# A change to a kernel

A Trainium2 kernel in Tile. Each change is traced through the code before it is run; then its result is given, and at the end why.

## The inputs

From the reference program:

~~~python
kernel_name = 'mk_conv_preact_d4_conv_nchw128_c5f77c'
~~~

The reference program's inputs, by name, type and shape:

~~~text
x: float32 [8, 128, 56, 56]
L0_conv_W_qkv: float32 [128, 384]
L0_conv_b_qkv: float32 [384]
L0_conv_lepe_w: float32 [128, 1, 3, 3]
L0_conv_lepe_b: float32 [128]
L0_conv_W_o: float32 [128, 128]
L0_conv_b_o: float32 [128]
L1_conv_gamma: float32 [128]
L1_conv_beta: float32 [128]
L1_conv_w_in: float32 [256, 128]
L1_conv_b_in: float32 [256]
L1_conv_w_ih: float32 [512, 256]
L1_conv_b_ih: float32 [512]
L1_conv_w_hh: float32 [512, 512]
L1_conv_b_hh: float32 [512]
L1_conv_w_out: float32 [128, 512]
L1_conv_b_out: float32 [128]
L2_conv_w3: float32 [128, 128, 3, 3]
L2_conv_w1: float32 [128, 128]
L2_conv_b: float32 [128, 128]
L3_conv_w1: float32 [128, 128, 3, 3]
L3_conv_w2: float32 [128, 128, 3, 3]
L3_conv_gamma1: float32 [128]
L3_conv_beta1: float32 [128]
L3_conv_mean1: float32 [128]
L3_conv_var1: float32 [128]
L3_conv_gamma2: float32 [128]
L3_conv_beta2: float32 [128]
L3_conv_mean2: float32 [128]
L3_conv_var2: float32 [128]
~~~

## The kernel

This version passes the check below. Parts that the changes do not touch are left out, as marked.

~~~python
import itertools
from contextlib import ExitStack
import numpy as np
import concourse.bass as bass
import concourse.tile as tile
from concourse import mybir
from concourse._compat import with_exitstack
F32 = mybir.dt.float32
I32 = mybir.dt.int32
U32 = mybir.dt.uint32
AF = mybir.ActivationFunctionType
ALU = mybir.AluOpType
AX = mybir.AxisListType
PSUM = bass.MemoryType.PSUM
P = 128
B = 8
HW = 56
NPX = HW * HW
NW = 7
WS = 8
NWIN = NW * NW
WPX = WS * WS
BLK = NW * WPX
NBLK = NPX // BLK
TOPK = 4
QSCALE = 128.0 ** -0.5
RIN, RH = 256, 512
# ... lines 28 to 30 left out
NCH = 21
TC = 150
LEAD = NCH * TC - NPX
WARM = 64
CL = P // 4
SEAM = 4e-6
@with_exitstack
def conv_stack_kernel(ctx: ExitStack, tc: tile.TileContext, a: dict, out: bass.AP):
    nc = tc.nc
    const = ctx.enter_context(tc.tile_pool(name="const", bufs=1))
    xpool = ctx.enter_context(tc.tile_pool(name="x", bufs=1))
    small = ctx.enter_context(tc.tile_pool(name="small", bufs=2))
    dram = ctx.enter_context(tc.tile_pool(name="dram", bufs=1, space=bass.MemoryType.DRAM))
    X = xpool.tile([P, B, NPX], F32, name="X")
    xkeep = dram.tile([B, P, NPX], F32, name="xkeep")
    def load_const(name, shape, pool=None):
        t = (pool or const).tile(shape, F32, name=f"c_{name}", tag=f"c_{name}")
        nc.scalar.dma_start(t, a[name])
        return t
    for b in range(2):
        nc.sync.dma_start(X[:, b, :], a["x"][b])
    gavg = load_const("gavg", [P, P])
    for b in range(2, B):
        nc.sync.dma_start(X[:, b, :], a["x"][b])
# ... lines 55 to 57 left out
    def inv_std(var, n, name):
        sd = small.tile([P, n], F32, name=f"sd_{name}", tag=f"sd{n}")
        nc.scalar.activation(sd, var, AF.Sqrt, bias=eps)
        r = small.tile([P, n], F32, name=f"r_{name}", tag=f"r{n}")
        nc.vector.reciprocal(r, sd)
        return sd, r
    def channel_stats(b, mv, name):
        st = small.tile([P, NBLK, 6], F32, name=f"st_{name}", tag="st")
        for i in range(NBLK):
            nc.vector.bn_stats(st[:, i, :], X[:, b, i * BLK : (i + 1) * BLK])
        nc.vector.bn_aggr(mv, st.rearrange("p i s -> p (i s)"))
    def group_stats(mean, var, n, psum, tag, name):
        pm = psum.tile([P, n], F32, name=f"pm_{name}", tag=tag)
        nc.tensor.matmul(pm, gavg, mean, start=True, stop=True)
        gm = small.tile([P, n], F32, name=f"gm_{name}", tag=f"gm{n}")
        nc.vector.tensor_copy(gm, pm)
        d = small.tile([P, n], F32, name=f"d_{name}", tag=f"d{n}")
        nc.vector.tensor_sub(d, mean, gm)
        e = small.tile([P, n], F32, name=f"e_{name}", tag=f"e{n}")
        nc.vector.tensor_mul(e, d, d)
        nc.vector.tensor_add(e, e, var)
        pv = psum.tile([P, n], F32, name=f"pv_{name}", tag=tag)
        nc.tensor.matmul(pv, gavg, e, start=True, stop=True)
        return gm, d, pv
    def group_norm(b, psum, tag, name, mv=None):
        if mv is None:
            mv = small.tile([P, 2], F32, name=f"mv_{name}", tag="mv")
            channel_stats(b, mv, name)
        gm, _, pv = group_stats(mv[:, 0:1], mv[:, 1:2], 1, psum, tag, name)
        _, r = inv_std(pv, 1, name)
        return gm, r
    with ExitStack() as l0:
        c0 = l0.enter_context(tc.tile_pool(name="c0", bufs=1))
# ... lines 91 to 102 stand in the diff
        wo = c0.tile([P, P], F32, name="wo")
        nc.scalar.dma_start(wo, a["L0_conv_W_o"])
        bqkv = c0.tile([P, 3], F32, name="bqkv")
        nc.scalar.dma_start(bqkv, a["L0_conv_b_qkv"].rearrange("(c p) -> p c", p=P))
        bv_row = c0.tile([P, P], F32, name="bv_row")
        nc.scalar.dma_start(
            bv_row, a["L0_conv_b_qkv"][2 * P : 3 * P].rearrange("(o c) -> o c", o=1).broadcast_to((P, P))
        )
        wlep = c0.tile([3 * CL, 3, 4, CL], F32, name="wlep")
        nc.scalar.dma_start(wlep, a["lepe_d"])
        lb = c0.tile([P, 1], F32, name="lb")
        nc.scalar.dma_start(lb, a["L0_conv_lepe_b"].rearrange("(p o) -> p o", o=1))
        bo = c0.tile([P, 1], F32, name="bo")
        nc.scalar.dma_start(bo, a["L0_conv_b_o"].rearrange("(p o) -> p o", o=1))
        bqs = c0.tile([P, 1], F32, name="bqs")
        nc.vector.tensor_scalar(bqs, bqkv[:, 0:1], QSCALE, None, ALU.mult)
        vimg = [dram.tile([P, PW, PW], F32, name=f"vimg{i}", tag=f"vimg{i}") for i in range(2)]
        vpix = [dram.tile([NWIN + 1, WPX, P], F32, name=f"vpix{i}", tag=f"vpix{i}") for i in range(2)]
        zero = c0.tile([P, 2, PW], F32, name="zero")
        nc.gpsimd.memset(zero, 0.0)
        vrow = []
        for i in range(2):
            nc.sync.dma_start(vimg[i][:, 0:PW:PW - 1, :], zero)
            t = c0.tile([P, WS, PW], F32, name=f"vrow{i}", tag=f"vrow{i}")
            nc.gpsimd.memset(t[:, :, 0:PW:PW - 1], 0.0)
            vrow.append(t)
        w3 = const.tile([3 * CL, 3, 4, CL], F32, name="w3")
        nc.scalar.dma_start(w3, a["w3_c"])
        m1 = c0.tile([P, P], F32, name="m1")
# ... lines 132 to 134 left out
        bmat = c0.tile([P, P], F32, name="bmat")
        nc.scalar.dma_start(bmat, a["L2_conv_b"])
        bsum = const.tile([P, 1], F32, name="bsum")
        nc.vector.tensor_reduce(bsum, bmat, AX.X, ALU.add)
# ... lines 139 to 144 left out
        for n in ("1", "2"):
            ga, be, me, va = (vec3(x + n) for x in ("gamma", "beta", "mean", "var"))
            _, s = inv_std(va, 1, f"l3_{n}")
            sc = const.tile([P, 1], F32, name=f"bns{n}", tag=f"bns{n}")
            nc.vector.tensor_mul(sc, s, ga)
            sh = const.tile([P, 1], F32, name=f"bnh{n}", tag=f"bnh{n}")
            nc.vector.tensor_mul(sh, me, sc)
            nc.vector.tensor_sub(sh, be, sh)
# ... lines 153 to 173 stand in the diff
                    nc.vector.bn_aggr(mv, stt.rearrange("p i s -> p (i s)"))
            def mean_mm():
# ... lines 176 to 182 stand in the diff
                st["e"] = small.tile([P, 1], F32, name=f"e0_{b}", tag="e0")
                nc.vector.tensor_mul(st["e"], d, d)
                nc.vector.tensor_add(st["e"], st["e"], mv[:, 1:2])
            def var_mm():
# ... lines 187 to 194 stand in the diff
            def normal(i):
                if i == 0:
                    invert()
                wins = slice(i * NW, (i + 1) * NW)
                nc.vector.tensor_scalar(
                    xw[:, wins, :].rearrange("p j (u v) -> p j u v", v=WS),
                    X[:, b, i * BLK : (i + 1) * BLK].rearrange("p (u j v) -> p j u v", u=WS, v=WS),
                    st["gm"], st["r"], ALU.subtract, ALU.mult,
                )
                nc.vector.tensor_reduce(xm[:, wins], xw[:, wins, :], AX.X, ALU.add)
            def keys_mm(i):
                st["pk", i] = psum(b, [P, BLK], f"pk_{b}_{i}")
                nc.tensor.matmul(
                    st["pk", i], wqkv[:, P : 2 * P], xwf[:, i * BLK : (i + 1) * BLK], start=True, stop=True
                )
            def keys_end(i):
                nc.vector.tensor_scalar(
                    kT[:, i * NW : (i + 1) * NW, :].rearrange("p w x -> p (w x)"), st["pk", i],
                    bqkv[:, 1:2], None, ALU.add,
                )
            def image_mm(i):
                st["pv", i] = psum(b, [P, BLK], f"pvt_{b}_{i}")
                nc.tensor.matmul(
                    st["pv", i], wqkv[:, 2 * P :], xwf[:, i * BLK : (i + 1) * BLK], start=True, stop=True
                )
            def image_end(i):
                t = vrow[i % 2]
                nc.scalar.activation(
                    t[:, :, 1 : 1 + HW].rearrange("p u (j v) -> p j u v", v=WS),
                    st["pv", i].rearrange("p (j u v) -> p j u v", u=WS, v=WS),
                    AF.Identity, bias=bqkv[:, 2:3],
                )
                nc.sync.dma_start(vimg[b % 2][:, 1 + i * WS : 1 + (i + 1) * WS, :], t)
            def pixels_mm(n):
                st["vp", n] = psum(b, [P, 4, P], f"pvp_{b}_{n}")
                for w in range(min(8, NWIN - 8 * n)):
                    h = (w % 2) * WPX
                    nc.tensor.matmul(
                        st["vp", n][h : h + WPX, w // 2, :], xw[:, 8 * n + w, :], wqkv[:, 2 * P :],
                        start=True, stop=True,
                    )
            def pixels_end(n):
                w0, pv = 8 * n, st["vp", n]
                t = strip.tile([P, 4, P], F32, name=f"vp_{b}_{n}", tag="vp")
                if n < NW - 1:
                    nc.vector.tensor_tensor(
                        t, pv, bv_row.rearrange("p (o c) -> p o c", o=1).broadcast_to((P, 4, P)), ALU.add
                    )
                    nc.sync.dma_start(
                        vpix[b % 2][w0 : w0 + 8].rearrange("(n h) x c -> (h x) n c", h=2), t
                    )
                else:
                    nc.vector.tensor_tensor(t[:WPX, 0, :], pv[:WPX, 0, :], bv_row[:WPX, :], ALU.add)
                    nc.sync.dma_start(vpix[b % 2][w0], t[:WPX, 0, :])
            def means_mm():
                st["pw"] = psum(b, [P, 2, NWIN], f"pw_{b}")
                for s in range(2):
                    nc.tensor.matmul(st["pw"][:, s], wqkv[:, s * P : (s + 1) * P], xm, start=True, stop=True)
            def means_end():
                st["qk"] = []
                for s, (mul, bias) in enumerate(((QSCALE / WPX, bqs), (1.0 / WPX, bqkv[:, 1:2]))):
                    t = samp.tile([P, NWIN], F32, name=f"qkw_{b}_{s}", tag=f"qkw{s}", bufs=1)
                    nc.vector.tensor_scalar(t, st["pw"][:, s], mul, bias, ALU.mult, ALU.add)
                    st["qk"].append(t)
            def route_mm():
                st["pl"] = psum(b, [NWIN, NWIN], f"pl_{b}")
                nc.tensor.matmul(st["pl"], st["qk"][0], st["qk"][1], start=True, stop=True)
            def route_end():
                logit = samp.tile([NWIN, NWIN], F32, name=f"logit_{b}", tag="logit", bufs=1)
                nc.vector.tensor_copy(logit, st["pl"])
                top = samp.tile([NWIN, 8], F32, name=f"top_{b}", tag="top", bufs=1)
                nc.vector.max(top, logit)
                topi = samp.tile([NWIN, 8], U32, name=f"topi_{b}", tag="topi", bufs=1)
                nc.vector.max_index(topi, top, logit)
                sel = samp.tile([NWIN, TOPK], I32, name=f"sel_{b}", tag="sel", bufs=1)
# ... lines 270 to 297 stand in the diff
                qs[b, i] = q
            return fill(mm, end)
        def neighbours(b, i):
            t = strip.tile([3 * CL, 4, (WS + 2) * PW], F32, name=f"v3_{b}_{i}", tag="v3", bufs=1)
            flat = vimg[b % 2].rearrange("(g c) u v -> c g (u v)", c=CL)
            for k in range(3):
                n = (WS + 2) * PW - k
                nc.sync.dma_start(
                    t[k * CL : (k + 1) * CL, :, :n], flat[:, :, i * WS * PW + k : i * WS * PW + k + n]
                )
            v3s[b, i] = t
        def depthwise(b, i):
            st = {}
            def mm():
                rows = v3s.pop((b, i)).rearrange("p g (u v) -> p g u v", v=PW)
                st["pl"] = ps_p.tile([P, WS, HW], F32, name=f"plep_{b}_{i}", tag="pp")
                for dy in range(3):
                    for g in range(4):
                        nc.tensor.matmul(
                            st["pl"][g * CL : (g + 1) * CL], wlep[:, dy, g, :], rows[:, g, dy : dy + WS, :HW],
                            start=(dy == 0), stop=(dy == 2),
                        )
# ... lines 320 to 326 stand in the diff
            nc.gpsimd.tensor_add(t, t, o[:, 1])
        def project(b, i):
            st, cols = {}, slice(i * BLK, (i + 1) * BLK)
            def mm():
                st["py"] = ps_p.tile([P, BLK], F32, name=f"py_{b}_{i}", tag="pp")
                nc.tensor.matmul(
                    st["py"], wo, lepes.pop((b, i)).rearrange("p u v -> p (u v)"), start=True, stop=True
                )
            def end():
                nc.vector.scalar_tensor_tensor(X[:, b, cols], st["py"], bo, X[:, b, cols], ALU.add, ALU.add)
                if i == 0:
                    st1[b] = small.tile([P, NBLK, 6], F32, name=f"st1_{b}", tag="st1")
                nc.vector.bn_stats(st1[b][:, i, :], X[:, b, cols])
                if i == NW - 1:
# ... lines 341 to 347 stand in the diff
            _, idx = nc.values_load_multi_w_load_instructions(
                selrs[b][0:1, w * TOPK : (w + 1) * TOPK],
                engines=[mybir.EngineType.Pool, mybir.EngineType.SP],
# ... lines 351 to 357 stand in the diff
                h = (t % 2) * WPX
                nc.sync.dma_start(
# ... lines 360 to 509 stand in the diff
        ps_1 = pre.enter_context(tc.tile_pool(name="ps_1", bufs=1, space=PSUM))
        win_t = c1.tile([P, RIN], F32, name="win_t")
        nc.sync.dma_start(win_t, a["w_in_t"])
        wih = c1.tile([P, KI, RH], F32, name="wih")
        nc.sync.dma_start(wih, a["w_ih_t"].rearrange("(k p) h -> p k h", p=P))
        whh = c1.tile([P, KH, RH], F32, name="whh")
        nc.sync.dma_start(whh, a["w_hh_t"].rearrange("(k p) h -> p k h", p=P))
        wout = c1.tile([P, KH, P], F32, name="wout")
# ... lines 518 to 531 left out
        mean = c1.tile([P, B], F32, name="mean1")
        nc.vector.tensor_copy(mean, mv1[:, :, 0])
        var = c1.tile([P, B], F32, name="var1")
        nc.vector.tensor_copy(var, mv1[:, :, 1])
        gm, d, pv = group_stats(mean, var, B, ps_1, "pa", "l1")
        sd, r = inv_std(pv, B, "l1")
# ... lines 538 to 540 left out
        nc.vector.tensor_reduce(mu, t, AX.X, ALU.add)
        nc.vector.tensor_scalar(mu, mu, 1.0 / B, None, ALU.mult)
# ... lines 543 to 545 left out
        nc.vector.tensor_mul(vr, var, r)
# ... lines 547 to 549 left out
        nc.vector.tensor_reduce(vb, vr, AX.X, ALU.add)
        nc.vector.tensor_scalar(vb, vb, 1.0 / B, None, ALU.mult)
        _, rb = inv_std(vb, 1, "l1b")
        nc.vector.tensor_mul(rb, rb, gamma)
        scl = c1.tile([P, B], F32, name="scl")
        nc.vector.tensor_scalar(scl, r, rb, None, ALU.mult)
        ctr = c1.tile([P, B], F32, name="ctr")
        nc.vector.scalar_tensor_tensor(ctr, sd, mu, gm, ALU.mult, ALU.add)
        pre.close()
        fast = ExitStack()
        row = fast.enter_context(tc.tile_pool(name="row", bufs=2))
        ps_r = fast.enter_context(tc.tile_pool(name="ps_r", bufs=2, space=PSUM))
        ps_a = fast.enter_context(tc.tile_pool(name="ps_a", bufs=2, space=PSUM))
        def pieces(t):
            c = 0 if t >= LEAD else 1
            at = c * TC + t - LEAD
# ... lines 566 to 600 left out
        def step(s, x, prev, hs, between=None):
            ps = [ps_r.tile([P, 2, NCH, B], F32, name=f"ps_{s}_{f}", tag=f"ps{f}") for f in range(2)]
            fresh = known(s) is None
            def mm(f, ks, h):
# ... lines 605 to 636 left out
        def outputs(s, hs):
            po = ps_a.tile([P, 2, NCH, B], F32, name=f"po_{s}", tag="po")
            def part(ks):
                for k in ks:
                    nc.tensor.matmul(po, wout[:, k, :], hs[k // 2][:, :, k % 2], start=(k == 0), stop=(k == KH - 1))
            def end():
                part((2, 3))
                for t in range(2):
                    c, dst = pieces(pixel(s) + t)
                    nc.vector.scalar_tensor_tensor(dst, po[:, t, c:], bout, dst, ALU.add, ALU.add)
            return [lambda: part((0, 1)), end]
        with tc.manual_schedule(engines={mybir.EngineType.PE}):
            END = WARM + TC
            x, prev, todo = prepare(0), None, []
            for s in range(0, END, 2):
# ... lines 652 to 666 left out
                if s + 2 == WARM:
                    first = [row.tile([P, 2, 2, NCH, B], F32, name=f"first{f}", tag=f"hs{f}", bufs=3) for f in range(2)]
# ... lines 669 to 675 left out
        for f in range(2):
            part = seam[:, 2 * f : 2 * f + 2]
# ... lines 678 to 695 left out
    with ExitStack() as l2:
        c2 = l2.enter_context(tc.tile_pool(name="c2", bufs=1))
        ps_g = l2.enter_context(tc.tile_pool(name="ps_g", bufs=2, space=PSUM))
# ... lines 699 to 706 left out
        def normed(b, pad, name, mv=None):
            gm, r = group_norm(b, ps_g, "pg", name, mv)
# ... lines 709 to 719 left out
        def spread(b):
            pad = pads2[b % 2]
            normed(b, pad, f"l2_{b}")
            flat = pad.rearrange("p u v -> p (u v)")
            for lo, hi in zip(CH, CH[1:]):
                for r in range(4):
                    for k in range(3):
                        n = (hi - lo) * PW - (k if hi == PW else 0)
                        queue = nc.sync if (r + k) % 2 == 0 else nc.scalar
                        queue.dma_start(
                            g3[k * CL : (k + 1) * CL, r, lo * PW : lo * PW + n],
                            flat[r * CL : (r + 1) * CL, lo * PW + k : lo * PW + k + n],
                        )
# ... lines 733 to 806 left out
        def prepare(b):
            end = {}
            mv = small.tile([P, 2], F32, name=f"mv3_{b}", tag="mv")
            def norm():
                gm, r = normed(b, pad3, f"l3_{b}", mv)
# ... lines 812 to 815 left out
            half = HW // 2
            sums = lambda y: column_sums(va, slice(1 + y, 1 + y + half), pad3[:, 1 + y : 1 + y + half, :])
            stats = lambda: channel_stats(b, mv, f"l3_{b}")
            return end, [stats, norm, lambda: sums(0), lambda: sums(half)]
        def layer3(b, end):
            then, steps = prepare(b + 1) if b + 1 < B else (None, [])
# ... lines 822 to 841 left out
        end, steps = prepare(0)
        for step in steps:
            step()
        for b in range(B):
            end = layer3(b, end)
def sequential_rnn(tc, a, X, c1, win_t, wih, whh, wout, bine, bg, bout, ctr, scl):
    nc = tc.nc
    with ExitStack() as st:
        seq = st.enter_context(tc.tile_pool(name="seq", bufs=1))
        row = st.enter_context(tc.tile_pool(name="seqrow", bufs=2))
        ps_r = st.enter_context(tc.tile_pool(name="sps_r", bufs=1, space=PSUM))
        ps_h = st.enter_context(tc.tile_pool(name="sps_h", bufs=1, space=PSUM))
        ps_a = st.enter_context(tc.tile_pool(name="sps_a", bufs=2, space=PSUM))
        _sequential_rnn(tc, a, X, seq, row, ps_r, ps_h, ps_a, win_t, wih, whh, wout, bine, bg, bout, ctr, scl)
def _sequential_rnn(tc, a, X, c1, row, ps_r, ps_h, ps_a, win_t, wih, whh, wout, bine, bg, bout, ctr, scl):
# ... lines 857 to 904 left out
    def outputs(off, h):
        u = next(uid)
        state = {}
        def mm(k):
            if k == 0:
                state["po"] = ps_a.tile([P, HW, B], F32, name=f"po_{u}", tag="pa")
            nc.tensor.matmul(state["po"], wout[:, k, :], h[k // 2][:, :, k % 2, :B], start=(k == 0), stop=(k == KH - 1))
# ... lines 912 to 917 left out
    def recur(i, between):
# ... lines 919 to 921 left out
        for t in range(HW):
            src, at = (hs[i], t - 1) if t else (hs[1 - i], HW - 1)
            pa = [ps_r.tile([P, RH // 2], F32, name=f"pa_{u}_{t}_{f}", tag=f"pa{f}") for f in range(2)]
            for f in range(2):
                for k in range(KH):
                    nc.tensor.matmul(
                        pa[f][32 * k : 32 * k + 32, :], src[k // 2][:, at, k % 2, :],
                        whh[:, k, f * (RH // 2) : (f + 1) * (RH // 2)], start=True, stop=True,
                    )
            for f in range(2):
                part = row.tile([P, RH // 2], F32, name=f"part_{u}_{t}_{f}", tag=f"part{f}")
                nc.vector.tensor_copy(part, pa[f])
                ph = ps_h.tile([P, 2, B], F32, name=f"ph_{u}_{t}_{f}", tag=f"ph{f}")
                for m in range(2):
                    nc.tensor.matmul(ph[:, m, :], part[:, m * P : (m + 1) * P], hsum, start=True, stop=True)
                g = row.tile([P, 2, B], F32, name=f"g_{u}_{t}_{f}", tag=f"g{f}")
                nc.vector.tensor_add(g, ph, xg[i][:, t, 2 * f : 2 * f + 2, :])
                nc.scalar.activation(hs[i][f][:, t, :, :B], g, AF.Tanh)
            while todo and (len(between) - len(todo)) * every <= t:
                todo.pop(0)()
        for step in todo:
            step()
    def row_pair(off, last):
        recur(0, gate_inputs(off + HW, xg[1]))
        recur(1, outputs(off, hs[0]) + ([] if last else gate_inputs(off + 2 * HW, xg[0])))
        for step in outputs(off + HW, hs[1]):
# ... lines 948 to 950 left out
    npair = HW // 2
    with tc.For_i(0, npair - 1, 1) as i:
        row_pair(i * (2 * HW), False)
    row_pair((npair - 1) * 2 * HW, True)
ORDER = np.arange(P).reshape(CL, 4).T.reshape(P)
def _layouts(inputs):
    g = {k: np.asarray(v) for k, v in inputs.items()}
    ch = np.arange(P)
    one = np.float32
    same = ORDER[:, None] % 4 == ORDER[None, :] % 4
    conv = lambda w: w[ORDER][:, ORDER].transpose(1, 2, 3, 0).reshape(P, 9, P)
    w3 = conv(g["L2_conv_w3"]).reshape(4, CL, 3, 3, 4, CL)
    lepe = np.zeros((3, CL, 3, 4, CL), one)
    lepe[:, np.arange(CL), :, :, np.arange(CL)] = (
        g["L0_conv_lepe_w"].reshape(4, CL, 3, 3).transpose(1, 3, 2, 0)
    )
    a = {
        "x": g["x"][:, ORDER].reshape(B, P, NPX),
        "lepe_d": lepe.reshape(3 * CL, 3, 4, CL),
        "w_in_t": g["L1_conv_w_in"].T[ORDER],
        "w_ih_t": g["L1_conv_w_ih"].T,
        "w_hh_t": g["L1_conv_w_hh"].T,
        "w_out_t": g["L1_conv_w_out"].T[:, ORDER],
        "w3_c": np.stack([w3[r, :, :, :, r, :] for r in range(4)]).transpose(3, 1, 2, 0, 4).reshape(3 * CL, 3, 4, CL),
        "w1_t": g["L2_conv_w1"].T[ORDER][:, ORDER],
        "w1c_t": conv(g["L3_conv_w1"]),
# ... lines 977 to 983 stand in the diff
    }
    for name in ("b_qkv", "lepe_b"):
        a["L0_conv_" + name] = g["L0_conv_" + name]
    a["L0_conv_W_qkv"] = g["L0_conv_W_qkv"][ORDER]
    a["L0_conv_W_o"] = g["L0_conv_W_o"][:, ORDER]
    a["L0_conv_b_o"] = g["L0_conv_b_o"][ORDER]
    for name in ("b_in", "b_ih", "b_hh"):
        a["L1_conv_" + name] = g["L1_conv_" + name]
# ... lines 992 to 994 left out
    for n in ("1", "2"):
        for name in ("gamma", "beta", "mean", "var"):
            a["L3_conv_" + name + n] = g["L3_conv_" + name + n][ORDER]
    return {k: np.ascontiguousarray(v) for k, v in a.items()}
def kernel(**inputs):
# ... lines 1000 to 1003 left out
    for name, v in _layouts(inputs).items():
        arrays[f"in_{name}_dram"] = v
        aps[name] = nc.dram_tensor(f"in_{name}_dram", v.shape, mybir.dt.from_np(v.dtype), kind="ExternalInput").ap()
# ... lines 1007 to 1010 left out
    y = r.results[0]["out_0_dram"].reshape(B, P, HW, HW)
    return y[:, np.argsort(ORDER)]
~~~

## The check

Each version is built for the chip and then run in the instruction-level simulator with its race detector on. The run must end, and the outputs must be finite and agree with the reference within bounds. A version can fail by a data race, a semaphore race, a deadlock, NaN or inf, wrong values, a read of memory that it has not written, or a refusal by the build. The simulator fills memory that was never written with NaN and refuses most reads of bytes that still belong to an earlier tile. Tile gives a tile its slot at its first write; tiles of one tag take their slots in the order in which the code first writes them, while other ready work may be reordered; a deadlock over slots is found when the kernel is built.

## Change 1, to the kernel above

~~~diff
--- before.py
+++ after.py
@@ -91,12 +91,12 @@
         samp = l0.enter_context(tc.tile_pool(name="samp", bufs=2))
         strip = l0.enter_context(tc.tile_pool(name="strip", bufs=2))
         win = l0.enter_context(tc.tile_pool(name="win", bufs=2))
-        ps_s = l0.enter_context(tc.tile_pool(name="ps_s", bufs=2, space=PSUM))
+        ps_s = l0.enter_context(tc.tile_pool(name="ps_s", bufs=1, space=PSUM))
         ps_t = l0.enter_context(tc.tile_pool(name="ps_t", bufs=1, space=PSUM))
         ps_o = l0.enter_context(tc.tile_pool(name="ps_o", bufs=1, space=PSUM))
         ps_p = l0.enter_context(tc.tile_pool(name="ps_p", bufs=1, space=PSUM))
         ident = load_const("ident", [P, P], c0)
-        hmask = load_const("hmask", [P, 4], c0)
+        hmask = load_const("hmask", [P, 2], c0)
         own = load_const("own", [P, P], c0)
         wqkv = c0.tile([P, 3 * P], F32, name="wqkv")
         nc.scalar.dma_start(wqkv, a["L0_conv_W_qkv"])
@@ -153,21 +153,18 @@
             bn.append((sc, sh))
         xw = samp.tile([P, NWIN, WPX], F32, name="xw", bufs=1)
         xwf = xw.rearrange("p w x -> p (w x)")
-        qs, ks, selrs, v3s, lepes, os_, st1 = {}, {}, {}, {}, {}, {}, {}
-        def fill(pe, end=None, before=None):
-            nothing = lambda: None
-            return before or nothing, pe, end or nothing
+        qs, ks, selrs, v3s, lepes, os_, st1, norms = {}, {}, {}, {}, {}, {}, {}, {}
+        def fill(pe, end=None, scalar=False):
+            return pe, end or (lambda: None), scalar
+        bank = itertools.count()
         def psum(b, shape, name):
             if b == 0:
-                return ps_s.tile(shape, F32, name=name, tag="s")
+                return ps_s.tile(shape, F32, name=name, tag=f"s{next(bank) % 4}")
             return ps_p.tile(shape, F32, name=name, tag="pp")
-        def preparation(b):
-            st = {}
-            xm = samp.tile([P, NWIN], F32, name=f"xm_{b}", tag="xm", bufs=1)
-            kT = samp.tile([P, NWIN, WPX], F32, name=f"kT_{b}", tag="kT")
-            mv = small.tile([P, 2], F32, name=f"mv0_{b}", tag="mv0")
-            stt = small.tile([P, NBLK, 6], F32, name=f"st0_{b}", tag="st0")
-            ks[b] = kT
+        def measure(b):
+            st = norms[b] = {}
+            mv = small.tile([P, 2], F32, name=f"mv0_{b}", tag="mv0", bufs=3)
+            stt = small.tile([P, NBLK, 6], F32, name=f"st0_{b}", tag="st0", bufs=3)
             def stats(i):
                 nc.vector.bn_stats(stt[:, i, :], X[:, b, i * BLK : (i + 1) * BLK])
                 if i == NBLK - 1:
@@ -176,7 +173,7 @@
                 st["pm"] = psum(b, [P, 1], f"pm0_{b}")
                 nc.tensor.matmul(st["pm"], gavg, mv[:, 0:1], start=True, stop=True)
             def mean_end():
-                st["gm"] = small.tile([P, 1], F32, name=f"gm0_{b}", tag="gm0")
+                st["gm"] = small.tile([P, 1], F32, name=f"gm0_{b}", tag="gm0", bufs=4)
                 nc.vector.tensor_copy(st["gm"], st["pm"])
                 d = small.tile([P, 1], F32, name=f"d0_{b}", tag="d0")
                 nc.vector.tensor_sub(d, mv[:, 0:1], st["gm"])
@@ -187,8 +184,14 @@
                 st["pv"] = psum(b, [P, 1], f"pv0_{b}")
                 nc.tensor.matmul(st["pv"], gavg, st["e"], start=True, stop=True)
             def var_end():
-                st["sd"] = small.tile([P, 1], F32, name=f"sd0_{b}", tag="sd0")
+                st["sd"] = small.tile([P, 1], F32, name=f"sd0_{b}", tag="sd0", bufs=4)
                 nc.scalar.activation(st["sd"], st["pv"], AF.Sqrt, bias=eps)
+            return stats, fill(mean_mm, mean_end), fill(var_mm, var_end, True)
+        def preparation(b):
+            st = norms.pop(b)
+            xm = samp.tile([P, NWIN], F32, name=f"xm_{b}", tag="xm", bufs=1)
+            kT = samp.tile([P, NWIN, WPX], F32, name=f"kT_{b}", tag="kT")
+            ks[b] = kT
             def invert():
                 st["r"] = small.tile([P, 1], F32, name=f"r0_{b}", tag="r0")
                 nc.vector.reciprocal(st["r"], st["sd"])
@@ -270,28 +273,21 @@
                 nc.vector.tensor_scalar(sel, topi[:, :TOPK], float(NWIN - 1), None, ALU.min)
                 selrs[b] = samp.tile([1, NWIN * TOPK], I32, name=f"selr_{b}", tag="selr")
                 nc.sync.dma_start(selrs[b], sel)
-            none = lambda: None
-            one, two = {}, {}
-            for i in range(NBLK):
-                one[i] = fill(none, before=lambda i=i: stats(i))
-            one[8] = fill(mean_mm, mean_end)
-            two[10] = fill(var_mm, var_end)
-            for i, at in enumerate((12, 16, 21, 26, 30, 35, 40)):
-                one[at] = fill(lambda i=i: keys_mm(i), lambda i=i: keys_end(i), lambda i=i: normal(i))
-            for n, at in enumerate((19, 22, 28, 33, 36, 41, 42)):
-                one[at] = fill(lambda n=n: pixels_mm(n), lambda n=n: pixels_end(n))
-            one[43] = fill(means_mm, means_end)
-            one[44] = fill(route_mm, route_end)
-            for i, at in enumerate((13, 20, 27, 29, 34, 38, 41)):
-                two[at] = fill(lambda i=i: image_mm(i), lambda i=i: image_end(i))
-            return one, two
+            return (
+                normal,
+                [fill(lambda i=i: keys_mm(i), lambda i=i: keys_end(i)) for i in range(NBLK)],
+                [fill(lambda i=i: image_mm(i), lambda i=i: image_end(i), True) for i in range(NBLK)],
+                [fill(lambda n=n: pixels_mm(n), lambda n=n: pixels_end(n)) for n in range(NBLK)],
+                fill(means_mm, means_end),
+                fill(route_mm, route_end),
+            )
         def queries(b, i):
             st = {}
             def mm():
                 st["pq"] = psum(b + i, [P, BLK], f"pq_{b}_{i}")
                 nc.tensor.matmul(st["pq"], wqkv[:, :P], xwf[:, i * BLK : (i + 1) * BLK], start=True, stop=True)
             def end():
-                q = strip.tile([P, NW, WPX], F32, name=f"q_{b}_{i}", tag="q")
+                q = strip.tile([P, NW, WPX], F32, name=f"q_{b}_{i}", tag="q", bufs=3)
                 nc.vector.tensor_scalar(
                     q.rearrange("p j x -> p (j x)"), st["pq"], bqkv[:, 0:1], QSCALE, ALU.add, ALU.mult
                 )
@@ -320,7 +316,11 @@
             def end():
                 lepes[b, i] = strip.tile([P, WS, HW], F32, name=f"lep_{b}_{i}", tag="lep")
                 nc.scalar.activation(lepes[b, i], st["pl"], AF.Identity, bias=lb)
-            return fill(mm, end)
+                if i + 1 < NBLK:
+                    neighbours(b, i + 1)
+                elif b + 1 < B:
+                    neighbours(b + 1, 0)
+            return fill(mm, end, True)
         def join(b, i):
             o, t = os_.pop((b, i)), lepes[b, i]
             nc.gpsimd.tensor_add(t, t, o[:, 0])
@@ -341,7 +341,7 @@
                     nc.vector.bn_aggr(mv1[:, b, :], st1[b].rearrange("p i s -> p (i s)"))
                     nc.sync.dma_start(xkeep[b], X[:, b, :])
             return fill(mm, end)
-        wins = {}
+        wins, pairs = {}, {}
         def gather(W):
             b, w = divmod(W, NWIN)
             i, j = divmod(w, NW)
@@ -351,7 +351,7 @@
                 min_val=0, max_val=NWIN - 1,
                 skip_runtime_bounds_check_because="indices of maxima over 49 values, clamped to 48",
             )
-            kw = win.tile([P, TOPK, WPX], F32, name=f"ks_{W}", tag="ks", bufs=3)
+            kw = win.tile([P, TOPK, WPX], F32, name=f"ks_{W}", tag="ks")
             vw = win.tile([P, 2, P], F32, name=f"vs_{W}", tag="vs", bufs=4)
             for t in range(TOPK):
                 nc.gpsimd.tensor_copy(kw[:, t : t + 1, :], ks[b][:, bass.ds(idx[t], 1), :])
@@ -360,150 +360,224 @@
                     vw[h : h + WPX, t // 2, :],
                     vpix[b % 2][bass.ds(idx[t], 1)].rearrange("o x c -> (o x) c"),
                 )
-            qm = win.tile([P, 4, WPX], F32, name=f"qm_{W}", tag="qm")
+            qm = win.tile([P, 2, WPX], F32, name=f"qm_{W}", tag="qm")
             nc.gpsimd.tensor_tensor(
-                qm, qs[b, i][:, j : j + 1, :].broadcast_to((P, 4, WPX)),
-                hmask.rearrange("p (h o) -> p h o", o=1).broadcast_to((P, 4, WPX)), ALU.mult,
+                qm, qs[b, i][:, j : j + 1, :].broadcast_to((P, 2, WPX)),
+                hmask.rearrange("p (h o) -> p h o", o=1).broadcast_to((P, 2, WPX)), ALU.mult,
             )
             wins[W] = dict(kw=kw.rearrange("p t x -> p (t x)"), vw=vw, qm=qm)
-        def scores(W):
+        def scores(p):
+            E, O = wins[2 * p], wins[2 * p + 1]
+            banks = [ps_s.tile([P, 2, TOPK * WPX], F32, name=f"s_{p}_{k}", tag=f"s{k}") for k in range(4)]
+            E["s"], O["s"] = banks[:2], banks[2:]
+            for half in range(2):
+                for s_, odd in ((E, half), (O, 1 - half)):
+                    for k in range(2):
+                        g = 2 * k + odd
+                        h = slice(g * CL, (g + 1) * CL)
+                        nc.tensor.matmul(
+                            s_["s"][k][:, odd, :], s_["qm"][h].rearrange("p h x -> p (h x)"), s_["kw"][h],
+                            start=True, stop=True,
+                        )
+            pairs[p] = dict(den=win.tile([P, 2, 4], F32, name=f"den_{p}", tag="den"))
+            for o, s_ in enumerate((E, O)):
+                s_["nmax"] = win.tile([P, 4], F32, name=f"nmax_{2 * p + o}", tag=f"nmax{o}")
+                s_["e"] = win.tile([P, 4, TOPK * WPX], F32, name=f"e_{2 * p + o}", tag=f"e{o}", bufs=1)
+                s_["den"] = pairs[p]["den"][:, o]
+        def maxima(W, k):
             s_ = wins[W]
-            s = ps_s.tile([P, 4, TOPK * WPX], F32, name=f"s_{W}", tag="s")
-            for g in (0, 2, 1, 3):
-                h = slice((g // 2) * 64, (g // 2 + 1) * 64)
-                nc.tensor.matmul(
-                    s[:, g, :], s_["qm"][h, 2 * (g % 2) : 2 * (g % 2) + 2, :], s_["kw"][h], start=True, stop=True
-                )
-            s_["s"] = s
-        def maxima(W):
-            s_ = wins[W]
-            s_["nmax"] = win.tile([P, 4], F32, name=f"nmax_{W}", tag="nmax")
-            nc.vector.tensor_reduce(s_["nmax"], s_["s"], AX.X, ALU.max, negate=True)
+            nc.vector.tensor_reduce(s_["nmax"][:, 2 * k : 2 * k + 2], s_["s"][k], AX.X, ALU.max, negate=True)
         def exponentials(W):
             s_ = wins[W]
-            e = win.tile([P, 4, TOPK * WPX], F32, name=f"e_{W}", tag="e")
-            den = win.tile([P, 4], F32, name=f"den_{W}", tag="den")
             for g in range(4):
                 nc.scalar.activation(
-                    e[:, g, :], s_["s"][:, g, :], AF.Exp, bias=s_["nmax"][:, g : g + 1],
-                    accum_out=den[:, g : g + 1],
-                )
-            s_.update(e=e, den=den)
-        def divisors(W):
-            s_ = wins[W]
-            rden = win.tile([P, 4], F32, name=f"rden_{W}", tag="rden")
-            nc.vector.reciprocal(rden, s_["den"])
-            s_["r"] = win.tile([P, 4, CL], F32, name=f"rc_{W}", tag="rc")
-            nc.gpsimd.tensor_tensor(
-                s_["r"], rden.rearrange("p (g o) -> p g o", o=1).broadcast_to((P, 4, CL)),
-                own.rearrange("p (g c) -> p g c", c=CL), ALU.mult,
-            )
+                    s_["e"][:, g, :], s_["s"][g // 2][:, g % 2, :], AF.Exp, bias=s_["nmax"][:, g : g + 1],
+                    accum_out=s_["den"][:, g : g + 1],
+                )
+        def divisors(p):
+            rden = win.tile([P, 2, 4], F32, name=f"rden_{p}", tag="rden")
+            nc.vector.reciprocal(rden, pairs[p]["den"])
+            pairs[p]["r"] = win.tile([P, 2, 4, CL], F32, name=f"rc_{p}", tag="rc", bufs=1)
+            for o in range(2):
+                nc.gpsimd.tensor_tensor(
+                    pairs[p]["r"][:, o],
+                    rden[:, o].rearrange("p (g c) -> p g c", c=1).broadcast_to((P, 4, CL)),
+                    own.rearrange("p (g c) -> p g c", c=CL), ALU.mult,
+                )
         def turn(W):
             s_ = wins[W]
-            s_["pt"] = [ps_t.tile([P, 4, P], F32, name=f"pt_{W}_{c}", tag=f"pt{c}") for c in range(2)]
+            pt = [ps_t.tile([P, 4, P], F32, name=f"pt_{W}_{c}", tag=f"pt{c}") for c in range(2)]
             for c in range(2):
                 for g in range(4):
-                    nc.tensor.transpose(s_["pt"][c][:, g, :], s_["e"][:, g, c * P : (c + 1) * P], ident)
+                    nc.tensor.transpose(pt[c][:, g, :], s_["e"][:, g, c * P : (c + 1) * P], ident)
             s_["eT"] = [win.tile([P, 4, P], F32, name=f"eT_{W}_{c}", tag=f"eT{c}") for c in range(2)]
-        def values(W):
-            s_ = wins[W]
-            po = ps_o.tile([P, 2, 2, WPX], F32, name=f"po_{W}", tag="po")
-            nc.tensor.transpose(
-                po[:, 1].rearrange("p h x -> p (h x)"), s_["r"].rearrange("p g c -> p (g c)"), ident
-            )
-            for c in range(2):
-                for g in range(4):
-                    ch = slice(g * CL, (g + 1) * CL)
-                    nc.tensor.matmul(
-                        po[ch, 0].rearrange("p h x -> p (h x)"), s_["vw"][:, c, ch], s_["eT"][c][:, g, :],
-                        start=(c == 0), stop=(c == 1),
-                    )
-            s_["po"] = po
-            s_["d"] = win.tile([P, 2, WPX], F32, name=f"d_{W}", tag="d")
-            nc.scalar.copy(s_["d"], po[:, 1])
-        def divide(W):
-            b, w = divmod(W, NWIN)
-            i, j = divmod(w, NW)
-            s_ = wins.pop(W)
-            if j == 0:
-                os_[b, i] = strip.tile([P, 2, WS, HW], F32, name=f"o_{b}_{i}", tag="o")
-            nc.vector.tensor_tensor(
-                os_[b, i][:, :, :, j * WS : (j + 1) * WS],
-                s_["po"][:, 0].rearrange("p h (u v) -> p h u v", v=WS),
-                s_["d"].rearrange("p h (u v) -> p h u v", v=WS), ALU.mult,
-            )
+            nc.vector.tensor_copy(s_["eT"][0], pt[0])
+            nc.scalar.copy(s_["eT"][1], pt[1])
+        def values(p):
+            po = ps_o.tile([P, 2, 2, 2 * WPX], F32, name=f"po_{p}", tag="po")
+            for o in range(2):
+                nc.tensor.transpose(po[:, o, 1], pairs[p]["r"][:, o].rearrange("p g c -> p (g c)"), ident)
+            for o in range(2):
+                s_ = wins[2 * p + o]
+                for c in range(2):
+                    for g in range(4):
+                        ch = slice(g * CL, (g + 1) * CL)
+                        nc.tensor.matmul(
+                            po[ch, o, 0], s_["vw"][:, c, ch], s_["eT"][c][:, g, :],
+                            start=(c == 0), stop=(c == 1),
+                        )
+            pairs[p]["po"] = po
+        def spread(p):
+            pairs[p]["d"] = win.tile([P, 2, 2 * WPX], F32, name=f"d_{p}", tag="d", bufs=1)
+            nc.scalar.copy(pairs[p]["d"], pairs[p]["po"][:, :, 1])
+        def divide(p):
+            s_ = pairs.pop(p)
+            for o in range(2):
+                W = 2 * p + o
+                b, w = divmod(W, NWIN)
+                i, j = divmod(w, NW)
+                del wins[W]
+                if j == 0:
+                    os_[b, i] = strip.tile([P, 2, WS, HW], F32, name=f"o_{b}_{i}", tag="o")
+                n = 2 if o == 0 and j + 1 < NW else 1
+                if o == 1 and j > 0:
+                    continue
+                dst = os_[b, i].rearrange("p h u v -> p (h u) v")[:, :, j * WS : (j + n) * WS]
+                nc.vector.tensor_tensor(
+                    dst.rearrange("p r (o v) -> p o r v", v=WS),
+                    s_["po"][:, o : o + n, 0].rearrange("p o (r v) -> p o r v", v=WS),
+                    s_["d"][:, o : o + n].rearrange("p o (r v) -> p o r v", v=WS), ALU.mult,
+                )
         def run(f):
-            for part in f:
+            for part in f[:2]:
                 part()
-        one, two = preparation(0)
-        for at in sorted({*one, *two}):
-            for f in (one, two):
-                if at in f:
-                    run(f[at])
-        run(queries(0, 0))
+        stats, mean, var = measure(0)
+        for i in range(NBLK):
+            stats(i)
+        run(mean)
+        run(var)
+        normal, keys, image, pixels, means, route = preparation(0)
+        for i in range(NBLK):
+            normal(i)
+            run(keys[i])
+            run(image[i])
+            if i:
+                run(pixels[i - 1])
+        for f in (pixels[-1], means, route, queries(0, 0), queries(0, 1)):
+            run(f)
         neighbours(0, 0)
-        END = B * NWIN
+        END, FIRST = B * NWIN // 2, -2
+        LIGHT, ONE, LONG = range(3)
+        made, jobs, hooks = {}, [], {}
+        def once(make, b):
+            if (make, b) not in made:
+                made[make, b] = make(b)
+            return made[make, b]
+        def job(ready, due, get, scalar=False, size=ONE):
+            jobs.append((due, ready, len(jobs), get, scalar, size))
+        def hook(p, f):
+            hooks.setdefault(p, []).append(f)
+        def pair_of(b, w):
+            return (b * NWIN + w) // 2
+        for b in range(B):
+            for i in range(NBLK):
+                q, last = pair_of(b, i * NW), pair_of(b, i * NW + NW - 1)
+                if b or i > 1:
+                    job(q - 8, q - 5, lambda b=b, i=i: queries(b, i))
+                job(q, last - 1, lambda b=b, i=i: depthwise(b, i), True, LONG)
+                job(last + 2, last + 5, lambda b=b, i=i: project(b, i))
+        for b in range(1, B):
+            at = [FIRST + i // 4 for i in range(NBLK)] if b == 1 else [pair_of(b - 2, 0) + 2 + 2 * i for i in range(NBLK)]
+            for i in range(NBLK):
+                hook(at[i], lambda b=b, i=i: once(measure, b)[0](i))
+            job(at[-1] + 1, at[-1] + 3, lambda b=b: once(measure, b)[1], size=LIGHT)
+            job(at[-1] + 2, at[-1] + 5, lambda b=b: once(measure, b)[2], True, LIGHT)
+            at = [pair_of(b - 1, i * NW) - 4 for i in range(NBLK)]
+            if b == 1:
+                at = [max(t, 3 + 5 * i // 2) for i, t in enumerate(at)]
+            due = pair_of(b, 0) - 3
+            for i in range(NBLK):
+                hook(at[i], lambda b=b, i=i: once(preparation, b)[0](i))
+                job(at[i] + 1, due, lambda b=b, i=i: once(preparation, b)[1][i])
+                job(at[i] + 1, due if i < 2 else pair_of(b, i * NW) - 8,
+                    lambda b=b, i=i: once(preparation, b)[2][i], True)
+                job(at[min(i + 1, NBLK - 1)] + 1, due, lambda b=b, i=i: once(preparation, b)[3][i])
+            job(at[-1] + 1, due - 2, lambda b=b: once(preparation, b)[4], size=LIGHT)
+            job(due - 1, due - 1, lambda b=b: once(preparation, b)[5], size=LIGHT)
+        jobs.sort(key=lambda t: t[:3])
+        plan = {}
+        for p in range(FIRST, END + 6):
+            ready = [t for t in jobs if t[1] <= p]
+            light = next((t for t in ready if t[5] == LIGHT), None)
+            ready = [t for t in ready if t[5] > LIGHT]
+            if ready and ready[0][5] == LONG and ready[0][0] <= p:
+                light = None
+            one = two = None
+            for t in ready:
+                scalar, size = t[4:]
+                if light and scalar or one and LONG == size and len(ready) < 12:
+                    continue
+                if not one and not scalar:
+                    one = t
+                elif not two:
+                    two = t
+                if one and two or two and two[5] == LONG and len(ready) < 12:
+                    break
+            plan[p] = (one, two, light)
+            for t in filter(None, plan[p]):
+                assert p <= t[0] + (t[5] == LONG), ("late", p, t)
+                jobs.remove(t)
+        assert not jobs
         ET = mybir.EngineType
         with tc.manual_schedule(engines={ET.PE, ET.Activation, ET.DVE, ET.Pool}):
-            gather(0)
-            late = None
-            one, two = {}, {}
-            for W in range(-1, END + 4):
-                b, w = divmod(W, NWIN)
-                i, j = divmod(w, NW)
-                here = 0 <= W < END
-                if w == 0 and here:
-                    one, two = preparation(b + 1) if b + 1 < B else ({}, {})
-                first, second = one.get(w) if here else None, two.get(w) if here else None
-                if here and j == 2:
-                    second = depthwise(b, i)
-                if here and j == 4:
-                    if i + 1 < NW:
-                        first = queries(b, i + 1)
-                    elif b + 1 < B:
-                        first = queries(b + 1, 0)
-                if W >= NW and j == 3:
-                    first = project(*divmod(W // NW - 1, NW))
-                if W + 2 < END:
-                    gather(W + 2)
-                if W + 1 < END:
-                    scores(W + 1)
-                if 0 <= W - 2 < END:
-                    divide(W - 2)
-                if here:
-                    divisors(W)
-                if W >= NW and j == 1:
-                    join(*divmod(W // NW - 1, NW))
-                if W + 1 < END:
-                    maxima(W + 1)
-                if late:
-                    late()
-                late = None
-                if here:
-                    turn(W)
-                    nc.vector.tensor_copy(wins[W]["eT"][0], wins[W]["pt"][0])
-                    nc.scalar.copy(wins[W]["eT"][1], wins[W]["pt"][1])
-                if W + 1 < END:
-                    exponentials(W + 1)
-                if first:
-                    first[1]()
-                    first[2]()
-                if 0 <= W - 1 < END:
-                    values(W - 1)
-                if second:
-                    second[0]()
-                    second[1]()
-                    late = second[2]
-                then = one.get(w + 1) if here else None
+            for p in range(FIRST, END + 6):
+                now, then = 0 <= p < END, 0 <= p + 1 < END
+                one, two, light = (t and t[3]() for t in plan[p])
+                E, O = 2 * p + 2, 2 * p + 1
                 if then:
-                    then[0]()
-                if here and w == 0 and 0 in one:
-                    one[0][0]()
-                if here and j == 3:
-                    if i + 1 < NW:
-                        neighbours(b, i + 1)
-                if here and w == NWIN - 2 and b + 1 < B:
-                    neighbours(b + 1, 0)
+                    scores(p + 1)
+                    maxima(E, 0)
+                    maxima(E, 1)
+                if now:
+                    turn(O)
+                if then:
+                    maxima(E + 1, 0)
+                    exponentials(E)
+                if one:
+                    one[0]()
+                    one[1]()
+                if then:
+                    maxima(E + 1, 1)
+                if now:
+                    values(p)
+                if p + 2 < END:
+                    gather(E + 2)
+                    gather(E + 3)
+                if then:
+                    exponentials(E + 1)
+                if now:
+                    spread(p)
+                for f in hooks.get(p, ()):
+                    f()
+                if two:
+                    two[0]()
+                    if not two[2]:
+                        two[1]()
+                if then:
+                    divisors(p + 1)
+                    turn(E)
+                if now:
+                    divide(p)
+                if two and two[2]:
+                    two[1]()
+                if light:
+                    light[0]()
+                    light[1]()
+                if now:
+                    for W in (O - 1, O):
+                        b, w = divmod(W, NWIN)
+                        if w % NW == NW - 1:
+                            join(b, w // NW)
     with ExitStack() as l1:
         c1 = l1.enter_context(tc.tile_pool(name="c1", bufs=1))
         pre = ExitStack()
@@ -977,7 +1051,7 @@
         "w2c_t": conv(g["L3_conv_w2"]),
         "ident": np.eye(P, dtype=one),
         "gavg": (ORDER[:, None] // 4 == ORDER[None, :] // 4).astype(one) / one(4),
-        "hmask": (ch[:, None] // 16 % 4 == np.arange(4)[None, :]).astype(one),
+        "hmask": (ch[:, None] // 16 % 2 == np.arange(2)[None, :]).astype(one),
         "own": (ch[:, None] // 64 == ch[None, :] // 16 % 2).astype(one),
         "hsum": (ch[:, None] % 32 == np.arange(B)[None, :]).astype(one),
         "m1": (~same).astype(one),
~~~

### Trace

1. Hunks in order.
 - `ps_s` goes from 2 bufs of one tag to 1 buf of four tags `s0..s3`; `hmask` becomes [P,2].
 - `preparation` is split: `measure(b)` keeps norms in `norms`, and tags mv0/st0 get 3 bufs, gm0/sd0 4.
 - The list of fills is returned; `q` gets 3 bufs; `depthwise` end now issues `neighbours`.
 - `kw` gets 2 bufs; `qm` is [P,2,64]; windows run in pairs (`scores(p)`, `e0/e1` at 1 buf, `rc` and `d` at 1 buf, `po` [P,2,2,128]).
 - A planner fills `plan` and `hooks`; the manual loop is rewritten; the host `hmask` changes.

2. PSUM. Each `s` tile is 2*256*4 = 2048 B, one bank, so four banks. `pt0`, `pt1` take two, `po` is 2*2*128*4 = 2048 B, one, and `pp` one. That makes 8, the full 16 KiB. The prologue's `tag=f"s{next(bank) % 4}"` tiles are at most 448*4 = 1792 B and fit. SBUF: `q` adds 1792 B, `kw` and `qm` give back 1024 B each, `d`, `rc` and `e` come out level, and the small tags add a few hundred bytes. Growth is negligible.

3. Are the scores still the same numbers? Head pair g lies on partitions 32g..32g+31; the mask `ch // 16 % 2` selects each 16-channel head inside it. lhsT is [32,128], rhs [32,256], output [128,256], all within one bank. Start partitions 0/32/64/96 are legal row tiles. Partition 64h+x again means head half h, which is what `own` expects. The old 64-row product with a four-way mask equals this one.

4. Can two row tiles collide in a bank? Issue order by (row tile, bank): (0,s0),(2,s1),(1,s2),(3,s3),(1,s0),(3,s1),(0,s2),(2,s3). Bank s0 is written by tile 0, then by tile 1. The Trainium skill's PSUM page says different row tiles writing one bank and quadrant at once collide and software must order them. The fifth matmul uses row tile 1, busy with the third; the TensorE page states that matmuls start and end in program order, so the third's end is not before the first's. The fifth follows the third on its own rows, so it trails the first's writes. The interleaving `((E, half), (O, 1 - half))` supplies that. What the race detector models here is not shown, so some risk stays.

5. Accumulation flags in `values`. Each transpose precedes all matmuls; for o=0, c=0 starts four separate quadrants, then c=1 adds to them. Only afterwards does o=1 start. No start falls between a group's two matmuls in its quadrant, and clearing bits leaves the earlier data. The sums are right.

6. Slot order, middle trip p=10 (E=22, O=21). `scores(11)` needs s0..s3, last read by `exponentials` at p=9. `e1` is rewritten by `exponentials(23)` after `turn(21)`; `e0` by `exponentials(22)` after `turn(20)` at p=9. `values(10)` uses eT of 20 and 21, both held. `rc` is rewritten by `divisors(11)` after `values(10)`. `d` and `po` were released by `divide(9)`. `gather(24)` reuses the kw/qm of 22, read by `scores(11)`, and the vw of 20, read by `values(10)`. First trips: p=-2 gathers 0 and 1; p=-1 scores pair 0 and turns window 0. Last: p=195 does no scores, turns 391, then values and divide. Code order releases every slot before its reuse.

7. `divide`: p=0 writes columns 0..15 with n=2. p=3: W=6 (j=6, n=1), then W=7 (j=0) opens the next `o` tile. W=48/49 crosses the image the same way. Shapes [P,n,16,8] agree on all operands. `join` follows `divide` in the iteration, and `depthwise` is at latest at `last`, its end before `join`; `lepes` exists.

8. Is `xw` (1 buf) overwritten early? `normal(b+1,i)` hooks at q_i-4; queries(b,i) are due q_i-5, and images i>=2 q_i-8. Keys, pixels and images of block 0 may formally run to q_0-3, after the q_0-4 hook. However, they become ready many trips before and sort first among equal dues; for b=1 the planner run by hand places K0 at 5, image 0 at 6 and pixels 0 at 8, well before the hook at 20. `xm`: means due q_0-5, next write q_0-4.

9. `kT` (2 bufs) is the sharp one: keys(2,0) is ready at p=21, yet `gather(48)`, reading kT(0), comes at p=22. At 21, DVE would wait on a Pool instruction behind `divisors(22)`, which needs a later DVE reciprocal: a cycle. Does the plan do that? By hand: p=19 takes K5 and Pix5 of image 1, p=20 takes K6 and Pix6, p=21 takes project(0,4) (due 22) and image 2 (due 23). p=22 takes queries(1,1) and project(0,5); p=23 is depthwise(0,6), p=24 queries(1,2) and image 3. Keys(2,0), due 46, comes later. For b=4 the danger trip is 70: lights at 67 and 69 bar scalars, so images of b=3 due 72..86 most likely remain and precede keys(4,0), due 95. That later trip was not simulated in full. For odd b the ready trip equals the gather trip, and Pool can reach that gather without a later DVE result.

10. Data order for `neighbours(b,i)`: it needs image block i+1. For b=2, i=1: block 2 due 48, issue at depthwise(2,0), p>=49. For i=0, blocks 0 and 1 have dues 46 and sort ahead of depthwise(1,6), due 47. `gather(49)` at 22 needs route (20), keys and pixels (20). `vimg` is complete before each read.

11. `q` with 3 bufs: queries(0,3) was planned at p=3; row 0's last gather (W=6) was at p=1. Generally the release is at q_i-9 or earlier and ready is q_i-8. `lep`: project(i-1) becomes ready about two trips before depthwise(i+1). The asserts catch lateness; the hand run to p=24 met none.

12. `sd0`, `gm0`: var(1) lands at p=1, `invert` at p=3. Tags with 4 bufs cover measure running two images ahead. `spread` is rebound later in the function, only after this loop has used it.

13. Weighing: no printed line yields a certain fault. The riskiest new accesses are the row-tile writes into one bank, ordered by the `half` loop, and kT reuse, kept off by the due-date sort. Residual risks are a bank conflict report, then a slot cycle or planner assertion in an unsimulated trip. The forecast is a pass.

Verdict before the run: it passes the check (chance of passing: 75 in 100).

### Result

The version failed with a data race.

~~~text
PsumBankConflict: PSUM bank conflict (core 0): PE WRITE(s_0_0_435) and the earlier PE WRITE(s_0_0_435) both use PSUM bank 0, partitions 0-31, and nothing orders them: the earlier instruction is PE instruction #71 and engine PE is only synchronized with PE instructions through #70. PSUM collision: two Tensor Engine matmuls from different row tiles (stationary operands at SBUF partitions 0 and 32, tiling mode 32x128) write the same PSUM bank quadrant (partitions 0-127 and 0-127) without ordering. The PE array runs different row tiles of one tiling mode concurrently; on trn2 this is NRT error 1004 (PSUM_COLLISION) at 4 or more fp32 columns per matmul and silently wrong sums at 1-2 columns.
Prior Instruction I-439 :  PE Matmult wait:S[Pool_49]>=8 out=[dt.float32@s_0_0_435_set:[[512, 128], [1, 256]]] in=[dt.float32@ks_0_395_set:[[256, 32], [1, 256]], dt.float32@qm_0_405_set:[[128, 32], [1, 128]]] start_tensor_calc=True stop_tensor_calc=True tile_size=(32, 128) tile_position=(0, 0) 
Current Instruction I-443 :  PE Matmult out=[dt.float32@s_0_0_435_set+256:[[512, 128], [1, 256]]] in=[dt.float32@ks_0_395_set+8192:[[256, 32], [1, 256]], dt.float32@qm_0_405_set+4096:[[128, 32], [1, 128]]] start_tensor_calc=True stop_tensor_calc=True tile_size=(32, 128) tile_position=(32, 0)  update:S[PE_49]+=5
~~~

## Trying a fix

I-439 and I-443 are the fifth-apart pair of `scores(0)`: `E["qm"]` and `E["kw"]` at partition 0 write columns 0-255 of `s_0_0`, and the same tiles at partition 32 write columns 256-511. The line `s_["s"][k][:, odd, :]` puts head pairs 2k and 2k+1 in one bank, while `h` now cuts 32 rows per head pair, so each bank is written from two row tiles. Each output covers all four quadrants. The `half` loop spaces these writes but adds no wait; queue order does not order different row tiles, as step 4 assumed. All four banks have this slip. A repair can give each bank one row tile. Four row tiles and four banks allow that: bank g holds head pair g of both windows, without returning to the wider mask.

~~~diff
--- before.py
+++ after.py
@@ -370,5 +370,5 @@
             E, O = wins[2 * p], wins[2 * p + 1]
             banks = [ps_s.tile([P, 2, TOPK * WPX], F32, name=f"s_{p}_{k}", tag=f"s{k}") for k in range(4)]
-            E["s"], O["s"] = banks[:2], banks[2:]
+            E["s"], O["s"] = [t[:, 0, :] for t in banks], [t[:, 1, :] for t in banks]
             for half in range(2):
                 for s_, odd in ((E, half), (O, 1 - half)):
@@ -377,5 +377,5 @@
                         h = slice(g * CL, (g + 1) * CL)
                         nc.tensor.matmul(
-                            s_["s"][k][:, odd, :], s_["qm"][h].rearrange("p h x -> p (h x)"), s_["kw"][h],
+                            s_["s"][g], s_["qm"][h].rearrange("p h x -> p (h x)"), s_["kw"][h],
                             start=True, stop=True,
                         )
@@ -387,10 +387,11 @@
         def maxima(W, k):
             s_ = wins[W]
-            nc.vector.tensor_reduce(s_["nmax"][:, 2 * k : 2 * k + 2], s_["s"][k], AX.X, ALU.max, negate=True)
+            for g in (2 * k, 2 * k + 1):
+                nc.vector.tensor_reduce(s_["nmax"][:, g : g + 1], s_["s"][g], AX.X, ALU.max, negate=True)
         def exponentials(W):
             s_ = wins[W]
             for g in range(4):
                 nc.scalar.activation(
-                    s_["e"][:, g, :], s_["s"][g // 2][:, g % 2, :], AF.Exp, bias=s_["nmax"][:, g : g + 1],
+                    s_["e"][:, g, :], s_["s"][g], AF.Exp, bias=s_["nmax"][:, g : g + 1],
                     accum_out=s_["den"][:, g : g + 1],
                 )
~~~

Every write to bank g now starts at partition 32g, so queue order covers both, and space is unchanged at four banks. Maxima of the odd window and exponentials of the even one now read the same banks from two engines; Tile orders such same-bank pairs within a tile, and all these edges follow code order, so no cycle arises. The remaining risk is a fault hidden behind the first scores, chiefly slot order for `kT` or an unsimulated trip. A pass is likelier. Chance of passing: 77 in 100.

The patched version passed the check.

The run confirms that one row tile per bank removes the conflict in the pair loop and that no slot cycle or late job appears; the patched version was not run on a chip. It cures the fault and keeps the 32-row products. It gives up separate banks for the two windows, so the odd window's maxima and the even window's exponentials, which read different banks before, are now ordered against each other on each shared bank. It also takes four reductions of one head pair per window where `maxima` had two of two head pairs. "Every write to bank g now starts at partition 32g" holds for the stationary operands in `scores` only: the prologue's full-height matmuls also use these banks. The pair called "fifth-apart" is the first and the fifth matmul of `scores(0)`, four apart.

## Why change 1 failed

The Trainium skill's PSUM page gives the rule: different row tiles may not access one bank at the same time, and software must synchronize them. Program order of matmuls is not that synchronization for the check.

Before the change each head group was multiplied over a 64-row half under the four-way mask. Groups 0 and 1 shared row tile 0 and one bank, groups 2 and 3 shared row tile 64 and the other, so no bank had two row tiles.

On a chip the outcome is unclear (not run). Row-tile collisions are measured to give an error or wrong sums, but here three other matmuls, one of them on rows 32, stand between the two writes.

The trace in hindsight. Step 4 had the right pair and the right order, then closed it with an ordering that the check does not accept: "The fifth follows the third on its own rows, so it trails the first's writes." It treated matmuls starting and ending in program order, plus a shared row tile, as ordering between two different row tiles. The PSUM page it cited leaves that to software. Writing down which row tiles each bank receives (`s0` and `s2`: 0 and 32; `s1` and `s3`: 64 and 96) would have shown the breach.

Step 4 also noted that the detector's model was unknown, yet step 13 fell back to "no printed line yields a certain fault", which is false for this check, as is its "ordered by the `half` loop". Step 2's totals hold, but its bound on the prologue's `s` tiles is false: `pixels_mm` asks `psum` for `[P, 4, P]`, 4*128*4 = 2048 B rather than at most 1792 B, which still fits one bank. Step 9 left a later trip unsimulated; the patched version, with the same planner, met no deadlock there.

To carry over. When a change splits matmuls into row tiles, list for each PSUM bank the start partitions of the stationary operands that write it. Two different row tiles of one tiling mode whose outputs share a bank and a 32-partition quadrant need an explicit ordering, and interleaving other matmuls or queue order does not count as one for this check.
